# A change to a kernel

A Trainium2 kernel in raw Bass. Each change is traced through the code before it is run; then its result is given, and at the end why.

## The inputs

From the reference program:

~~~python
kernel_name = 'mk_gnn_resnorm_d4_gnn_r64_822c5d'
~~~

The reference program's inputs, by name, type and shape:

~~~text
x: float32 [100000, 64]
src: int32 [25000]
dst: int32 [25000]
edge_attr_32: float32 [25000, 32]
L0_gnn_mW1: float32 [160, 128]
L0_gnn_mb1: float32 [128]
L0_gnn_mW2: float32 [128, 64]
L0_gnn_mb2: float32 [64]
L0_gnn_uW1: float32 [128, 128]
L0_gnn_ub1: float32 [128]
L0_gnn_uW2: float32 [128, 64]
L0_gnn_ub2: float32 [64]
L1_gnn_W: float32 [64, 64]
L1_gnn_b: float32 [64]
L2_gnn_gamma: float32 [64]
L2_gnn_beta: float32 [64]
L3_gnn_W_edge: float32 [128, 64]
L3_gnn_b_edge: float32 [64]
L3_gnn_W_res: float32 [64, 64]
L3_gnn_b_res: float32 [64]
~~~

## The kernel

This version passes the check below. Parts that the changes do not touch are left out, as marked.

~~~python
def build_gnn(nc, x, src, dst, edge_attr, mW1, mb1, mW2, mb2, uW1, ub1, uW2, ub2,
              W1, b1, gamma, beta, W_edge, b_edge, W_res, b_res, out):
    import concourse.bass as bass
    from concourse import mybir
    from contextlib import ExitStack
    f32 = mybir.dt.float32
    i32 = mybir.dt.int32
    ALU = mybir.AluOpType
    ACT = mybir.ActivationFunctionType
    AX = mybir.AxisListType
    N, D = x.shape
    E, DE = edge_attr.shape
    HID = mW1.shape[1]
    P = 125
    D2 = 2 * D
    CT = 4
    CE = CT * P
    NT = E // P
    STEPS = E // (2 * CE)
    R = 8
    BLOCKS = N // (P * R)
    HALF = NT // 2
    PA = 112
    EPS = 1e-5
# ... lines 25 to 31 stand in the diff
    slot_table = nc.dram_tensor("slot_table", (N, 1), f32, kind="Internal").ap()
    same_row = nc.dram_tensor("same_row", (1, E), f32, kind="Internal").ap()
    forget_row = nc.dram_tensor("forget_row", (1, E), f32, kind="Internal").ap()
    gather_view = [t.rearrange("e (k d) -> (e k) d", k=2) for t in tables]
    ctx = ExitStack()
    with ctx:
        def sb(name, shape, dt=f32):
            return ctx.enter_context(nc.sbuf_tensor(name, shape, dt))
        def sem(name):
            return ctx.enter_context(nc.semaphore(name))
        ident = sb("ident", [128, 128])
        ones_row = sb("ones_row", [1, CE])
        ones2 = sb("ones2", [128, 2])
        center2 = sb("center2", [128, 128])
        w_upd_top = sb("w_upd_top", [128, 128])
        w_upd_bot = sb("w_upd_bot", [128, 128])
        w_upd_agg = sb("w_upd_agg", [128, 128])
        w_out_a = sb("w_out_a", [128, 128])
        w_out_b = sb("w_out_b", [128, 128])
# ... lines 51 to 54 left out
        w_gamma = sb("w_gamma", [128, 128])
        w_l2_dense = sb("w_l2_dense", [128, 128])
        w_l3 = sb("w_l3", [128, 128])
# ... lines 58 to 61 left out
        bias = [sb(f"bias_{l}", [128, 8, D]) for l in range(4)]
        bias_raw = sb("bias_raw", [128, 4, D])
        col_mb1 = sb("col_mb1", [128, 1])
        col_ub1 = sb("col_ub1", [128, 1])
# ... lines 66 to 81 left out
        dst_col = sb("dst_col", [P, NT], i32)
        src_col = sb("src_col", [P, NT], i32)
        last_col = sb("last_col", [P, NT], i32)
# ... lines 85 to 100 stand in the diff
        e_val = two("e_val", [P, CT])
        e_slot = two("e_slot", [P, CT])
        e_fix = two("e_fix", [P, CT])
        e_rows = two("e_rows", [P, CT, D2])
        e_src = two("e_src", [P, CT, D2])
        e_attr = two("e_attr", [P, CT, DE])
        e_mask = two("e_mask", [128, CE])
# ... lines 108 to 110 left out
        e_hidS = two("e_hidS", [128, CE])
        e_msg = two("e_msg", [D, CE])
        e_agg = two("e_agg", [128, CE])
        e_deg = two("e_deg", [1, CE])
        e_u = two("e_u", [P, 2 * CT, D])
        e_sq = two("e_sq", [P, 2 * CT, D])
        e_new = two("e_new", [P, 2 * CT, D])
# ... lines 118 to 130 stand in the diff
        ld_i = sem("ld_i")
        k_dve = sem("k_dve")
        k_flags = sem("k_flags")
        k_tr = sem("k_tr")
        k_idx = sem("k_idx")
        k_ready = sem("k_ready")
        flags_out = sem("flags_out")
        slots_clear = sem("slots_clear")
        out_done = sem("out_done")
        def pair(name):
            return [sem(f"{name}_{c}") for c in range(2)]
        slots_set = pair("slots_set")
        slot_idx = pair("slot_idx")
# ... lines 144 to 157 stand in the diff
        prod = pair("prod")
        biased = pair("biased")
        sq = pair("sq")
        summed = pair("summed")
        std = pair("std")
        inv = pair("inv")
        new = pair("new")
# ... lines 165 to 178 stand in the diff
        upd_hid = pair("upd_hid"); upd_relu = pair("upd_relu")
        src_sq = pair("src_sq"); own_sq = pair("own_sq")
        sums = pair("sums"); stat = pair("stat"); raw_std = pair("raw_std"); var_ok = pair("var_ok")
        scaled = pair("scaled"); scaled_tr = pair("scaled_tr"); scaled_T = pair("scaled_T")
# ... lines 183 to 185 left out
        def in_turn(*chains):
            live = list(chains)
            while live:
                for chain in list(live):
                    if next(chain, "end") == "end":
# ... lines 191 to 223 stand in the diff
        def stepper(eng, s, per, t):
            done = [0]
            def step(ins):
                done[0] += 1
                ins.then_inc(s, 1)
                eng.wait_ge(s, per * t + done[0])
            return step
        def rows_dma(eng, o, i, s):
            eng.dma_start(o[0:PA], i[0:PA]).then_inc(s, 16)
            eng.dma_start(o[PA:P], i[PA:P]).then_inc(s, 16)
        def dense_rows(a, n):
            return a[bass.ds(n * (P * R), P * R), :].rearrange("(p r) d -> p r d", r=R)
        def edge_cols(a, t, c):
            return a[0:1, bass.ds(t * (2 * CE) + c * CE, CE)]
        def edge_rows(a, t, c):
            return a[bass.ds(t * (2 * CE) + c * CE, CE), :].rearrange("(j p) d -> p j d", p=P)
        def tile_cols(a, t, c):
            return a[:, bass.ds(t * (2 * CT) + c * CT, CT)]
        @block.sync
        def _(sp):
# ... lines 244 to 270 left out
            ):
                sp.dma_start(o, i).then_inc(ld_w, 16)
            sp.wait_ge(k_flags, 1)
            sp.dma_start(halves(same_row[0, :], 0), same_f[:, :, :]).then_inc(flags_out, 16)
            sp.dma_start(halves(forget_row[0, :], 0), forget_f[:, :, :]).then_inc(flags_out, 16)
            sp.wait_ge(flags_out, 32)
            def load_dense(n):
# ... lines 278 to 290 stand in the diff
                else:
# ... lines 292 to 301 stand in the diff
                rows = e_new[c][:, :, :].rearrange("p (j k) d -> p j (k d)", k=2)
                rows_dma(sp, edge_rows(tables[l], t, c), rows, y.stored[c])
            def step(l, t):
                for c in range(2):
                    load(l, t, c)
                load_dense(base[l] + t)
                if not isinstance(t, int) or t > 0:
# ... lines 309 to 338 stand in the diff
            for c in range(2):
                sp.wait_ge(slots_set[c], 16 * CT * STEPS)
                sp.wait_ge(L[3].stored[c], 16 * CT * STEPS)
            sp.wait_ge(slots_clear, 16)
        @block.gpsimd
        def _(pool):
# ... lines 345 to 352 left out
                pool.memset(w[:, :], 0.0)
            for c in range(2):
                pool.memset(e_agg[c][:, :], 0.0)
# ... lines 356 to 374 stand in the diff
                    ap=e_idx[c][:, k:k + 1], axis=0)).then_inc(s, 16)
            def scatter(table, i, c, k, s):
                pool.indirect_dma_start(out=table, out_offset=bass.IndirectOffsetOnAxis(
                    ap=e_idx[c][:, k:k + 1], axis=0), in_=i, in_offset=None,
                    bounds_check=N - 1, oob_is_err=False).then_inc(s, 16)
            def layer0(t):
                for c in range(2):
# ... lines 382 to 388 stand in the diff
                    for j in range(CT):
                        scatter(slot_table, e_val[c][:, j:j + 1], c, 2 * CT + j, slots_set[c])
# ... lines 391 to 403 stand in the diff
                for c in range(2):
                    again(pool, L[3].stored[c], 16 * CT, t)
                    pool.tensor_copy(e_idx[c][:, CT:2 * CT], tile_cols(last_col, t, c)).then_inc(last_idx[c], 1)
                    pool.wait_ge(last_idx[c], t + 1)
                    pool.wait_ge(new[c], L[3].n0 + t + 1)
# ... lines 409 to 439 left out
        def _(pe):
# ... lines 441 to 447 left out
            def pair_transposes(o, rows, s):
                for q in range(CT):
                    last = pe.transpose(o[:, q * P:(q + 1) * P], rows(q), ident[0:P, 0:P])
                if s is not None:
                    last.then_inc(s, 1)
                return last
            def products(o, width, terms, s):
                for q in range(CT):
                    for k, (a, w) in enumerate(terms):
# ... lines 457 to 485 stand in the diff
                again(pe, biased[c], 1, y.n0 + t)
                pair_transposes(b0, lambda q: e_rows[c][:, q, :], None)
                pe.wait_ge(y.attr[c], 32 * t + 32)
                for q in range(CT):
                    last = pe.transpose(b1[0:DE, q * P:(q + 1) * P], e_attr[c][:, q, :], ident[0:P, 0:P])
                last.then_inc(tr[c], 1)
# ... lines 492 to 503 left out
                pe.matmul(b1[:, 0:CE], w_upd_bot[:, :], e_rowsT[c][:, :], start=True, stop=True).then_inc(upd_hid[c], 1)
# ... lines 505 to 507 left out
            def transpose_sources(y, b1, c, t, width):
                pe.wait_ge(y.got[c], 16 * CT * t + 16 * CT)
                pe.nop(nofuse=True)
                for q in range(CT):
# ... lines 512 to 522 stand in the diff
                pe.wait_ge(scanned[c], y.n0 + t + 1)
                again(pe, biased[c], 1, y.n0 + t)
                products(b0, D2, ((e_agg[c], w_l1[:, :]),), prod[c])
            def layer2(t, c):
                y, (b0, b1) = L[2], e_bank[c]
                again(pe, scaled_T[c], 1, t)
                pe.wait_ge(src_sq[c], t + 1)
                transpose_sources(y, b1, c, t, D2)
# ... lines 531 to 545 stand in the diff
                products(b0, D2, ((e_srcT[c], w_gamma[:, :]),), prod[c])
            def layer3(t, c):
# ... lines 548 to 553 left out
                pe.matmul(b1[0:D, 0:CE], w_xj[:, :], e_srcT[c][:, :], start=True, stop=True)
                pe.matmul(b0[0:D, 0:CE], w_xi[:, :], e_rowsT[c][:, :], start=True, stop=True).then_inc(vz[c], 1)
# ... lines 556 to 562 stand in the diff
            def norm(o_sq, u, var, o_std, biased, squared, summed, stded, k):
                act.wait_ge(biased, k)
                act.activation(o_sq, u, ACT.Square).then_inc(squared, 1)
# ... lines 566 to 597 stand in the diff
                                biased[c], sq[c], summed[c], std[c], y.n0 + t + 1)
            def rows_T(l, t, c):
                act.wait_ge(tr[c], L[l].n0 + t + 1)
                act.activation(e_rowsT[c][:, :], e_bank[c][0][:, 0:CE], ACT.Copy).then_inc(rowsT[c], 1)
            def layer0(t, c):
# ... lines 603 to 605 left out
                act.activation(e_hid[c][:, :], e_bank[c][0][:, 0:CE], ACT.Relu, bias=col_mb1[:, :]).then_inc(msg_relu[c], 1)
# ... lines 607 to 612 left out
                act.activation(e_hidS[c][:, :], e_bank[c][1][:, 0:CE], ACT.Relu, bias=col_ub1[:, :]).then_inc(upd_relu[c], 1)
                yield
                yield from tail(0, t, c, 2 * CT)
            def layer1(t, c):
                yield
                yield from tail(1, t, c, 2 * CT)
# ... lines 619 to 629 stand in the diff
                act.activation(e_srcT[c][:, :], e_bank[c][1][:, 0:CE], ACT.Copy).then_inc(scaled_T[c], 1)
                yield
                yield from tail(2, t, c, 2 * CT)
            def layer3(t, c):
                rows_T(3, t, c)
                yield
                act.wait_ge(z_in[c], t + 1)
# ... lines 637 to 643 stand in the diff
            dve.wait_ge(k_ident, 2)
            dve.wait_ge(ld_i, 16 * 8)
# ... lines 646 to 665 left out
            for h in range(2):
                a, b = h * D, (h + 1) * D
                center(center2[a:b, a:b], ident[a:b, a:b], a, b)
# ... lines 669 to 674 stand in the diff
                for r in range(1, 8):
                    link(dve.tensor_copy(bias[l][:, r, :], bias[l][:, 0, :]))
# ... lines 677 to 681 left out
            dve.engine_nop().then_inc(k_idx, 1)
            dve.engine_nop().then_inc(k_ready, 1)
            def norm(o_var, i_sq, o_inv, i_std, o_new, u, squared, summed, stded, inverted, normed, k):
                dve.wait_ge(squared, k)
                dve.tensor_reduce(o_var, i_sq, AX.X, ALU.add).then_inc(summed, 1)
                dve.wait_ge(stded, k)
                dve.reciprocal(o_inv, i_std).then_inc(inverted, 1)
# ... lines 689 to 730 stand in the diff
                if l == 2:
                    dve.tensor_tensor(e_u[c][:, :, :], e_bank[c][0][0:P, :].rearrange("p (r d) -> p r d", d=D),
                                      e_u[c][:, :, :], ALU.add).then_inc(biased[c], 1)
                    return
                dve.tensor_tensor(e_u[c][:, 0:width, :], e_bank[c][0][0:P, 0:width * D].rearrange("p (r d) -> p r d", d=D),
                                  bias[l][0:P, 0:width, :], ALU.add).then_inc(biased[c], 1)
            def tail(l, t, c):
                y = L[l]
                width = CT if l == 3 else 2 * CT
# ... lines 740 to 762 stand in the diff
                yield
# ... lines 764 to 808 stand in the diff
                yield
                tail(2, t, c)
            def layer3(t, c):
                dve.wait_ge(tr[c], L[3].n0 + t + 1)
# ... lines 813 to 833 stand in the diff
def kernel(**inputs):
    import numpy as _np
# ... lines 836 to 848 left out
~~~

## The check

Each version is built for the chip and then run in the instruction-level simulator with its race detector on. The run must end, and the outputs must be finite and agree with the reference within bounds. A version can fail by a data race, a semaphore race, a deadlock, NaN or inf, wrong values, a read of memory that it has not written, or a refusal by the build. The simulator fills memory that was never written with NaN and refuses most reads of bytes that still belong to an earlier tile. The race detector takes semaphore waits and drains, with what follows from them, as order. Queue order serves between TensorE's matmuls and transposes, except in the row-tile case below; on another engine it does not order a compute instruction's write after an earlier compute instruction's read, whatever the distance. It also counts as data races, when nothing orders them, two engines on one PSUM bank and 32-partition quadrant, reads included; two matmuls from different row tiles of one tiling mode into one bank and quadrant; and two Pool instructions in which different Q7 cores both read or both write the same 16 partitions, the cores being counted from each operand's start partition. A wait on an engine's compute instruction covers its earlier compute instructions. Most reads of SBUF or PSUM bytes last written under another tensor's name are refused, padding included.

## Change 1, to the kernel above

~~~diff
--- before.py
+++ after.py
@@ -25,7 +25,7 @@
     STD_EPS_INV = 1.0 / EPS
     FAR = 1048576.0
     N_LOADS = 23
-    STAT_STEPS = 18
+    STAT_STEPS = 9
     LOW = -3.0e38
     assert BLOCKS == 4 * STEPS and NT == 2 * HALF and D2 == 128 and HID == 128
     tables = [nc.dram_tensor(f"edge_rows_{l}", (E, D2), f32, kind="Internal").ap() for l in range(3)]
@@ -85,16 +85,17 @@
         source_row = sb("source_row", [P, NT], i32)
         edge2_i = sb("edge2_i", [P, NT], i32)
         edge2 = sb("edge2", [P, NT])
+        inv_n = sb("inv_n", [P, NT])
+        inv_n1 = sb("inv_n1", [P, NT])
         d_rows = sb("d_rows", [P, R * D])
-        d_rowsT = [sb(f"d_rowsT{h}", [128, CE]) for h in range(2)]
+        d_rowsT = [sb(f"d_rowsT{l}", [128, CE]) for l in range(4)]
         d_hid = [sb(f"d_hid{h}", [128, CE]) for h in range(2)]
-        d_u = [sb(f"d_u{h}", [P, R, D]) for h in range(2)]
-        d_sq = [sb(f"d_sq{h}", [P, R, D]) for h in range(2)]
-        d_x = [sb(f"d_x{l}", [P, R, D]) for l in range(3)]
-        d_out = sb("d_out", [P, R, D])
-        d_var = [sb(f"d_var{h}", [P, R]) for h in range(2)]
-        d_std = [sb(f"d_std{h}", [P, R]) for h in range(2)]
-        d_inv = [sb(f"d_inv{h}", [P, R]) for h in range(2)]
+        d_u = [sb(f"d_u{l}", [P, R, D]) for l in range(4)]
+        d_sq = [sb(f"d_sq{l}", [P, R, D]) for l in range(4)]
+        d_x = [sb(f"d_x{l}", [P, R, D]) for l in range(4)]
+        d_var = [sb(f"d_var{l}", [P, R]) for l in range(4)]
+        d_std = [sb(f"d_std{l}", [P, R]) for l in range(4)]
+        d_inv = [sb(f"d_inv{l}", [P, R]) for l in range(4)]
         def two(name, shape, dt=f32):
             return [sb(f"{name}{c}", shape, dt) for c in range(2)]
         e_idx = two("e_idx", [P, 3 * CT], i32)
@@ -118,13 +119,10 @@
         e_var = two("e_var", [P, 2 * CT])
         e_std = two("e_std", [P, 2 * CT])
         e_inv = two("e_inv", [P, 2 * CT])
-        e_small = two("e_small", [P, 12, CT])
-        e_mean2 = two("e_mean2", [P, CT, 2])
-        e_rstd2 = two("e_rstd2", [P, CT, 2])
+        e_small = two("e_small", [P, 8, CT])
         bank = [ctx.enter_context(nc.psum_tensor(f"bank{i}", [128, 512], f32)) for i in range(8)]
-        d_bank = bank[0:3]
-        d_bank_b = bank[7]
-        e_bank = [bank[3:5], bank[5:7]]
+        d_bank = bank[0:4]
+        e_bank = [bank[4:6], bank[6:8]]
         k_zero = sem("k_zero")
         k_ident = sem("k_ident")
         ld_w = sem("ld_w")
@@ -144,14 +142,21 @@
         slot_got = pair("slot_got")
         slot_fix = pair("slot_fix")
         src_known = pair("src_known")
+        count_flag = pair("count_flag")
+        count_scan = pair("count_scan")
+        count_col = pair("count_col")
+        count_step = pair("count_step")
         d_load, d_hm, d_relu, d_store = [
             sem(f"dense_{n}") for n in ("loaded", "hidden", "relu", "stored")]
         d_tr, d_ev, d_mm, d_us, d_sqs, d_vs, d_sd, d_iv, d_xs = [
-            pair(f"dense_{n}") for n in ("transposed", "evacuated", "product", "biased", "squared", "summed", "std",
-                                         "inverse", "normed")]
+            [sem(f"dense_{n}{l}") if l != 1 or n not in ("transposed", "evacuated", "product") else None for l in range(4)]
+            for n in ("transposed", "evacuated", "product", "biased", "squared", "summed", "std", "inverse", "normed")]
         class Layer:
             pass
         L = [Layer() for _ in range(4)]
+        idx = pair("idx")
+        flag = pair("flag")
+        own_rows = pair("own_rows")
         tr = pair("tr")
         scanned = pair("scanned")
         rowsT = pair("rowsT")
@@ -165,14 +170,10 @@
         for l, y in enumerate(L):
             y.n0 = l * STEPS
             y.r0 = STEPS if l == 3 else 0
-            y.idx = pair(f"idx{l}")
             y.got = pair(f"got{l}")
-            y.flag = pair(f"flag{l}")
             y.stored = pair(f"stored{l}")
             if l == 0:
                 y.attr = pair("attr0")
-            else:
-                y.rows = pair(f"rows{l}")
         attr_T = pair("attr_T")
         msg_hid = pair("msg_hid"); msg_relu = pair("msg_relu")
         msg_out = pair("msg_out"); msg_sb = pair("msg_sb")
@@ -191,33 +192,24 @@
                         live.remove(chain)
         base = {0: 0, "slots": STEPS, 1: 2 * STEPS, 2: 3 * STEPS}
         def phases(eng, dense, layers, slots):
-            a, b = dense
-            def step0(t):
-                n = base[0] + t
-                if isinstance(t, int):
-                    in_turn(layers[0](t, 0), layers[0](t, 1), a(n))
-                else:
-                    in_turn(layers[0](t, 0), layers[0](t, 1), a(n), b(n - 1))
-            def step_slots(t):
-                n = base["slots"] + t
-                if slots is not None:
-                    slots(t)
-                in_turn(a(n), b(n - 1))
-            def step1(t):
-                n = base[1] + t
-                in_turn(layers[1](t, 0), layers[1](t, 1), a(n), b(n - 1))
-            def step2(t):
-                n = base[2] + t
-                in_turn(layers[2](t, 0), layers[2](t, 1), a(n), b(n - 1))
-            def step3(t):
-                if isinstance(t, int):
-                    in_turn(layers[3](t, 0), layers[3](t, 1), b(BLOCKS - 1))
-                else:
-                    in_turn(layers[3](t, 0), layers[3](t, 1))
-            for step in (step0, step_slots, step1, step2, step3):
-                step(0)
-                with eng.Fori(1, STEPS) as t:
-                    step(t)
+            def dense_at(n):
+                return [dense[l](n - l) for l in range(4) if not isinstance(n, int) or 0 <= n - l < BLOCKS]
+            def run(first, peeled, step):
+                for t in range(peeled):
+                    step(first, t)
+                with eng.Fori(peeled, STEPS) as t:
+                    step(first, t)
+            def layer_step(l):
+                def step(first, t):
+                    in_turn(layers[l](t, 0), layers[l](t, 1), *(dense_at(first + t) if l < 3 or isinstance(t, int) else ()))
+                return step
+            def slots_step(first, t):
+                in_turn(slots(t, 0), slots(t, 1), *dense_at(first + t))
+            run(base[0], 3, layer_step(0))
+            run(base["slots"], 1, slots_step)
+            run(base[1], 1, layer_step(1))
+            run(base[2], 1, layer_step(2))
+            run(BLOCKS, 3, layer_step(3))
         def again(eng, s, per, t):
             if not isinstance(t, int) or t > 0:
                 eng.wait_ge(s, per * t)
@@ -278,13 +270,13 @@
                 again(sp, d_tr[0], 1, n)
                 rows_dma(sp, d_rows[:, :].rearrange("p (r d) -> p r d", r=R), dense_rows(x, n), d_load)
             def store_dense(n):
-                sp.wait_ge(d_xs[1], 2 * n + 2)
-                rows_dma(sp, dense_rows(out, n), d_out, d_store)
+                sp.wait_ge(d_xs[3], n + 1)
+                rows_dma(sp, dense_rows(out, n), d_x[3], d_store)
             def load(l, t, c):
                 y = L[l]
                 again(sp, scanned[c], 1, y.n0 + t)
-                flag = forget_row if l == 3 else same_row
-                sp.dma_start(e_mask[c][:, :], edge_cols(flag, t, c)[0, :].partition_broadcast(128)).then_inc(y.flag[c], 16)
+                flags = forget_row if l == 3 else same_row
+                sp.dma_start(e_mask[c][:, :], edge_cols(flags, t, c)[0, :].partition_broadcast(128)).then_inc(flag[c], 16)
                 if l == 0:
                     again(sp, tr[c], 1, t)
                     rows_dma(sp, e_attr[c], edge_rows(edge_attr, t, c), y.attr[c])
@@ -292,10 +284,10 @@
                     if l == 1:
                         again(sp, biased[c], 1, y.n0 + t)
                     elif l == 2:
-                        again(sp, scaled[c], 1, t)
+                        again(sp, scaled_tr[c], 1, t)
                     else:
                         again(sp, tr[c], 1, y.n0 + t)
-                    rows_dma(sp, e_rows[c], edge_rows(tables[l - 1], t, c), y.rows[c])
+                    rows_dma(sp, e_rows[c], edge_rows(tables[l - 1], t, c), own_rows[c])
             def store(l, t, c):
                 y = L[l]
                 sp.wait_ge(new[c], y.n0 + t + 1)
@@ -309,30 +301,38 @@
                     for c in range(2):
                         store(l, t - 1, c)
                 if l > 0 or not isinstance(t, int):
-                    store_dense(base[l] + t - 2)
+                    store_dense(base[l] + t - 4)
             def after_layer(l):
                 for c in range(2):
                     store(l, STEPS - 1, c)
                 for c in range(2):
                     sp.wait_ge(L[l].stored[c], 32 * STEPS)
-            step(0, 0)
-            step(0, 1)
-            with sp.Fori(2, STEPS) as t:
+            def slots_step(t):
+                for c in range(2):
+                    again(sp, count_scan[c], 1, t)
+                    sp.dma_start(e_mask[c][0:1, :], edge_cols(same_row, t, c)).then_inc(count_flag[c], 16)
+                load_dense(base["slots"] + t)
+                store_dense(base["slots"] + t - 4)
+            for t in range(4):
+                step(0, t)
+            with sp.Fori(4, STEPS) as t:
                 step(0, t)
             after_layer(0)
-            with sp.Fori(0, STEPS) as t:
-                load_dense(base["slots"] + t)
-                store_dense(base["slots"] + t - 2)
+            slots_step(0)
+            with sp.Fori(1, STEPS) as t:
+                slots_step(t)
+            for c in range(2):
+                sp.wait_ge(count_scan[c], STEPS)
             for l in (1, 2):
                 step(l, 0)
                 with sp.Fori(1, STEPS) as t:
                     step(l, t)
                 after_layer(l)
-            for c in range(2):
-                load(3, 0, c)
-            store_dense(BLOCKS - 2)
-            store_dense(BLOCKS - 1)
-            with sp.Fori(1, STEPS) as t:
+            for t in range(4):
+                for c in range(2):
+                    load(3, t, c)
+                store_dense(BLOCKS - 4 + t)
+            with sp.Fori(4, STEPS) as t:
                 for c in range(2):
                     load(3, t, c)
             sp.wait_ge(d_store, 32 * BLOCKS)
@@ -356,19 +356,17 @@
                 pool.memset(e_srcT[c][:, :], 0.0)
                 pool.memset(e_hid[c][:, :], 0.0)
                 pool.memset(e_deg[c][:, :], 0.0)
-                pool.memset(e_mean2[c][:, :, :], 0.0)
-                pool.memset(e_rstd2[c][:, :, :], STD_EPS_INV)
             pool.memset(ident[:, :], 0.0).then_inc(k_zero, 1)
             pool.iota(edge2_i[:, :], pattern=[[2 * P, NT]], base=0, channel_multiplier=2).then_inc(k_ident, 1)
             pool.wait_ge(k_zero, 1)
             pool.affine_select(out=ident[:, :], in_=ident[:, :], compare_op=ALU.not_equal, fill=1.0, base=0,
                                pattern=[[-1, 128]], channel_multiplier=1).then_inc(k_ident, 1)
             pool.wait_ge(k_idx, 1)
-            def copy_idx(c, t, s, parts):
+            def copy_idx(c, t, s, n, parts):
                 for k, table in enumerate(parts):
                     last = pool.tensor_copy(e_idx[c][:, k * CT:(k + 1) * CT], tile_cols(table, t, c))
                 last.then_inc(s, 1)
-                pool.wait_ge(s, t + 1)
+                pool.wait_ge(s, n + 1)
                 pool.nop(nofuse=True)
             def gather(o, table, c, k, s):
                 pool.indirect_dma_start(out=o, out_offset=None, in_=table, in_offset=bass.IndirectOffsetOnAxis(
@@ -382,7 +380,7 @@
                     again(pool, tr[c], 1, t)
                     again(pool, slots_set[c], 16 * CT, t)
                     pool.tensor_copy(e_val[c][:, :], tile_cols(edge2, t, c))
-                    copy_idx(c, t, L[0].idx[c], (dst_col, src_col, last_col))
+                    copy_idx(c, t, idx[c], t, (dst_col, src_col, last_col))
                     for j in range(CT):
                         gather(e_rows[c][:, j, 0:D], x, c, j, L[0].got[c])
                         gather(e_rows[c][:, j, D:D2], x, c, CT + j, L[0].got[c])
@@ -391,13 +389,13 @@
             def slots(t):
                 for c in range(2):
                     again(pool, src_known[c], 1, t)
-                    copy_idx(c, t, slot_idx[c], (src_col,))
+                    copy_idx(c, t, slot_idx[c], t, (src_col,))
                     for j in range(CT):
                         gather(e_slot[c][:, j:j + 1], slot_table, c, j, slot_got[c])
             def sources(l, t):
                 for c in range(2):
                     again(pool, tr[c], 1, L[l].n0 + t)
-                    copy_idx(c, t, L[l].idx[c], (source_row,))
+                    copy_idx(c, t, idx[c], L[l].n0 + t, (source_row,))
                     for j in range(CT):
                         gather(e_src[c][:, j, 0:D], gather_view[l - 1], c, j, L[l].got[c])
             def results(t):
@@ -457,29 +455,40 @@
                         last = pe.matmul(o[0:P, q * width:(q + 1) * width], a[:, q * P:(q + 1) * P], w,
                                          start=k == 0, stop=k == len(terms) - 1)
                 last.then_inc(s, 1)
-            def dense_a(n):
-                b = d_bank
+            def dense0(n):
+                b0, b1 = d_bank[0:2]
                 pe.wait_ge(d_load, 32 * n + 32)
-                again(pe, d_us[0], 2, n)
-                pair_transposes(b[0], lambda q: d_rows[:, q * D2:(q + 1) * D2], d_tr[0])
+                again(pe, d_relu, 1, n)
+                pair_transposes(b1, lambda q: d_rows[:, q * D2:(q + 1) * D2], d_tr[0])
                 yield
                 pe.wait_ge(d_ev[0], n + 1)
-                pe.matmul(b[1][:, 0:CE], w_upd_top[:, :], d_rowsT[0][:, :], start=True, stop=True)
-                pe.matmul(b[2][:, 0:CE], w_upd_bot[:, :], d_rowsT[0][:, :], start=True, stop=True).then_inc(d_hm, 1)
+                again(pe, d_us[0], 1, n)
+                pe.matmul(b0[:, 0:CE], w_upd_top[:, :], d_rowsT[0][:, :], start=True, stop=True)
+                pe.matmul(b1[:, 0:CE], w_upd_bot[:, :], d_rowsT[0][:, :], start=True, stop=True).then_inc(d_hm, 1)
                 yield
                 pe.wait_ge(d_relu, n + 1)
-                products(b[0], D2, ((d_hid[0], w_out_a[:, :]), (d_hid[1], w_out_b[:, :]), (d_rowsT[0], center2[:, :])), d_mm[0])
-            def dense_b(n):
-                for k, w in ((1, w_l2_dense), (2, w_l3)):
-                    pe.wait_ge(*((d_xs[0], 2 * n + 2) if k == 1 else (d_xs[1], 2 * n + 1)))
-                    if k == 1:
-                        again(pe, d_us[1], 2, n)
-                    pair_transposes(d_bank_b, lambda q: d_x[k][:, 2 * q:2 * q + 2, :].rearrange("p r d -> p (r d)"), d_tr[1])
-                    yield
-                    pe.wait_ge(d_ev[1], 2 * n + k)
-                    products(d_bank_b, D2, ((d_rowsT[1], w[:, :]),), d_mm[1])
-                    yield
-                    yield
+                products(b0, D2, ((d_hid[0], w_out_a[:, :]), (d_hid[1], w_out_b[:, :]), (d_rowsT[0], center2[:, :])), d_mm[0])
+            def dense1(n):
+                yield
+            def dense_linear(n, l, w):
+                pe.wait_ge(d_xs[l - 1], n + 1)
+                again(pe, d_us[l], 1, n)
+                pair_transposes(d_bank[l], lambda q: d_x[l - 1][:, 2 * q:2 * q + 2, :].rearrange("p r d -> p (r d)"), d_tr[l])
+                yield
+                pe.wait_ge(d_ev[l], n + 1)
+                products(d_bank[l], D2, ((d_rowsT[l], w[:, :]),), d_mm[l])
+            def dense2(n):
+                return dense_linear(n, 2, w_l2_dense)
+            def dense3(n):
+                return dense_linear(n, 3, w_l3)
+            def counts(t, c):
+                yield
+                pe.wait_ge(count_scan[c], t + 1)
+                again(pe, count_step[c], 4, t)
+                for q in range(CT):
+                    last = pe.matmul(e_bank[c][1][0:P, q:q + 1], e_deg[c][0:1, q * P:(q + 1) * P],
+                                     ones_row[0:1, 0:1], start=True, stop=True)
+                last.then_inc(count_col[c], 1)
             def layer0(t, c):
                 y, (b0, b1) = L[0], e_bank[c]
                 pe.wait_ge(y.got[c], 32 * CT * t + 32 * CT)
@@ -512,11 +521,13 @@
                     last = pe.transpose(b1[0:width, q * P:(q + 1) * P], e_src[c][:, q, 0:width], ident[0:P, 0:P])
                 last.then_inc(tr[c], 1)
             def transpose_rows(y, b0, c, t):
-                pe.wait_ge(y.rows[c], 32 * t + 32)
+                pe.wait_ge(own_rows[c], 32 * (y.n0 - STEPS + t) + 32)
                 again(pe, biased[c], 1, y.n0 + t)
                 pair_transposes(b0, lambda q: e_rows[c][:, q, :], None)
             def layer1(t, c):
                 y, (b0, b1) = L[1], e_bank[c]
+                if isinstance(t, int):
+                    pe.wait_ge(count_step[c], 4 * STEPS)
                 again(pe, scanned[c], 1, y.n0 + t)
                 transpose_sources(y, b1, c, t, D)
                 yield
@@ -531,15 +542,12 @@
                 yield
                 pe.wait_ge(scanned[c], y.n0 + t + 1)
                 for q in range(CT):
-                    pe.matmul(b1[0:P, 2 * q:2 * q + 2], e_agg[c][:, q * P:(q + 1) * P], ones2[:, :], start=True, stop=True)
-                for q in range(CT):
-                    last = pe.matmul(b1[0:P, 2 * CT + q:2 * CT + q + 1], e_deg[c][0:1, q * P:(q + 1) * P],
-                                     ones_row[0:1, 0:1], start=True, stop=True)
+                    last = pe.matmul(b1[0:P, 2 * q:2 * q + 2], e_agg[c][:, q * P:(q + 1) * P], ones2[:, :], start=True, stop=True)
                 last.then_inc(sums[c], 1)
                 yield
                 yield
                 pe.wait_ge(scaled[c], t + 1)
-                pair_transposes(b1, lambda q: e_sq[c][:, 2 * q:2 * q + 2, :].rearrange("p r d -> p (r d)"), scaled_tr[c])
+                pair_transposes(b1, lambda q: e_rows[c][:, q, :], scaled_tr[c])
                 yield
                 pe.wait_ge(scaled_T[c], t + 1)
                 again(pe, biased[c], 1, y.n0 + t)
@@ -556,7 +564,7 @@
                 yield
                 pe.wait_ge(z_relu[c], t + 1)
                 products(b0, D, ((e_rowsT[c], w_l3[:, 0:D]), (e_hid[c], center2[:, 0:D])), prod[c])
-            phases(pe, (dense_a, dense_b), (layer0, layer1, layer2, layer3), None)
+            phases(pe, (dense0, dense1, dense2, dense3), (layer0, layer1, layer2, layer3), counts)
         @block.scalar
         def _(act):
             act.wait_ge(k_ready, 1)
@@ -566,32 +574,34 @@
                 yield
                 act.wait_ge(summed, k)
                 act.activation(o_std, var, ACT.Sqrt, bias=col_eps[0:P, :], scale=1.0 / D).then_inc(stded, 1)
-            def norm_d(h, n, k):
-                return norm(d_sq[h][:, :, :], d_u[h][:, :, :], d_var[h][:, :], d_std[h][:, :],
-                            d_us[h], d_sqs[h], d_vs[h], d_sd[h], 2 * n + k)
-            def evacuate(b, h, k):
-                act.wait_ge(d_tr[h], k)
-                act.activation(d_rowsT[h][:, :], b[:, 0:CE], ACT.Copy).then_inc(d_ev[h], 1)
-            def dense_a(n):
-                again(act, d_mm[0], 1, n)
-                evacuate(d_bank[0], 0, n + 1)
+            def dense_norm(l, n):
+                return norm(d_sq[l][:, :, :], d_u[l][:, :, :], d_var[l][:, :], d_std[l][:, :],
+                            d_us[l], d_sqs[l], d_vs[l], d_sd[l], n + 1)
+            def evacuate(b, l, n):
+                again(act, d_mm[l], 1, n)
+                act.wait_ge(d_tr[l], n + 1)
+                act.activation(d_rowsT[l][:, :], b[:, 0:CE], ACT.Copy).then_inc(d_ev[l], 1)
+            def dense0(n):
+                evacuate(d_bank[1], 0, n)
                 yield
                 act.wait_ge(d_hm, n + 1)
                 for h in range(2):
-                    last = act.activation(d_hid[h][:, :], d_bank[1 + h][:, 0:CE], ACT.Relu, bias=col_ub1[:, :])
+                    last = act.activation(d_hid[h][:, :], d_bank[h][:, 0:CE], ACT.Relu, bias=col_ub1[:, :])
                 last.then_inc(d_relu, 1)
                 yield
-                yield from norm_d(0, n, 1)
-                yield from norm_d(0, n, 2)
-            def dense_b(n):
-                again(act, d_mm[1], 2, n)
-                evacuate(d_bank_b, 1, 2 * n + 1)
-                yield
-                yield from norm_d(1, n, 1)
-                yield
-                evacuate(d_bank_b, 1, 2 * n + 2)
-                yield
-                yield from norm_d(1, n, 2)
+                yield from dense_norm(0, n)
+            def dense1(n):
+                yield from dense_norm(1, n)
+            def dense2(n):
+                evacuate(d_bank[2], 2, n)
+                yield
+                yield from dense_norm(2, n)
+            def dense3(n):
+                evacuate(d_bank[3], 3, n)
+                yield
+                yield from dense_norm(3, n)
+            def counts(t, c):
+                yield
             def tail(l, t, c, width):
                 y = L[l]
                 yield from norm(e_sq[c][:, 0:width, :], e_u[c][:, 0:width, :], e_var[c][:, 0:width], e_std[c][:, 0:width],
@@ -619,11 +629,11 @@
             def layer2(t, c):
                 act.wait_ge(L[2].got[c], 16 * CT * t + 16 * CT)
                 act.activation(e_src[c][:, :, D:D2], e_src[c][:, :, 0:D], ACT.Square).then_inc(src_sq[c], 1)
-                act.wait_ge(L[2].rows[c], 32 * t + 32)
+                act.wait_ge(own_rows[c], 32 * (L[2].n0 - STEPS + t) + 32)
                 act.activation(e_u[c][:, 0:CT, :], e_rows[c][:, :, 0:D], ACT.Square).then_inc(own_sq[c], 1)
                 yield
                 act.wait_ge(var_ok[c], t + 1)
-                act.activation(e_small[c][:, 10, :], e_small[c][:, 6, :], ACT.Sqrt).then_inc(raw_std[c], 1)
+                act.activation(e_small[c][:, 7, :], e_small[c][:, 6, :], ACT.Sqrt).then_inc(raw_std[c], 1)
                 yield
                 yield
                 act.wait_ge(scaled_tr[c], t + 1)
@@ -637,7 +647,7 @@
                 act.activation(e_hid[c][0:D, :], e_msg[c][:, :], ACT.Relu, bias=col_be[:, :]).then_inc(z_relu[c], 1)
                 yield
                 yield from tail(3, t, c, CT)
-            phases(act, (dense_a, dense_b), (layer0, layer1, layer2, layer3), None)
+            phases(act, (dense0, dense1, dense2, dense3), (layer0, layer1, layer2, layer3), counts)
         @block.vector
         def _(dve):
             link = stepper(dve, k_dve, 0, 0)
@@ -669,6 +679,8 @@
                 link(dve.tensor_tensor(w_raw[a:b, 3, :], w_raw[a:b, 2, :], ident[a:b, a:b], ALU.add))
                 center(w_l3[a:b, a:b], w_raw[a:b, 3, :], a, b)
                 link(dve.tensor_scalar(w_gamma[a:b, a:b], center2[a:b, a:b], col_gamma[a:b, :], None, ALU.mult))
+                if h == 1:
+                    link(dve.tensor_scalar(w_gamma[a:b, a:b], w_gamma[a:b, a:b], STD_EPS_INV, None, ALU.mult))
                 link(dve.tensor_scalar(w_l2_dense[a:b, a:b], center2[a:b, a:b], row_mean[a:b, 2:3], None, ALU.mult))
             for l in range(4):
                 center(bias[l][:, 0, :], bias_raw[:, l, :], 0, 128)
@@ -689,42 +701,44 @@
                 dve.wait_ge(inverted, k)
                 width = u.shape[1]
                 dve.tensor_tensor(o_new, u, o_inv.unsqueeze(2).to_broadcast([P, width, D]), ALU.mult).then_inc(normed, 1)
-            def norm_d(h, n, k, o_new):
-                norm(d_var[h][:, :], d_sq[h][:, :, :], d_inv[h][:, :], d_std[h][:, :], o_new, d_u[h][:, :, :],
-                     d_sqs[h], d_vs[h], d_sd[h], d_iv[h], d_xs[h], 2 * n + k)
-            def add_bias(h, a, l):
-                dve.tensor_tensor(d_u[h][:, :, :], a, bias[l][0:P, :, :], ALU.add).then_inc(d_us[h], 1)
-            def from_psum(b, h, k, l):
-                dve.wait_ge(d_mm[h], k)
-                add_bias(h, b[0:P, :].rearrange("p (r d) -> p r d", d=D), l)
-            def dense_a(n):
-                yield
-                yield
-                from_psum(d_bank[0], 0, n + 1, 0)
-                yield
-                norm_d(0, n, 1, d_x[0][:, :, :])
-                dve.wait_ge(d_xs[0], 2 * n + 1)
-                add_bias(0, d_x[0][:, :, :], 1)
-                yield
-                again(dve, d_tr[1], 2, n)
-                norm_d(0, n, 2, d_x[1][:, :, :])
-            def dense_b(n):
-                yield
-                from_psum(d_bank_b, 1, 2 * n + 1, 2)
-                yield
-                norm_d(1, n, 1, d_x[2][:, :, :])
-                yield
-                yield
-                from_psum(d_bank_b, 1, 2 * n + 2, 3)
+            def dense_norm(l, n):
+                norm(d_var[l][:, :], d_sq[l][:, :, :], d_inv[l][:, :], d_std[l][:, :], d_x[l][:, :, :], d_u[l][:, :, :],
+                     d_sqs[l], d_vs[l], d_sd[l], d_iv[l], d_xs[l], n + 1)
+            def from_psum(b, l, n):
+                dve.wait_ge(d_mm[l], n + 1)
+                dve.tensor_tensor(d_u[l][:, :, :], b[0:P, :].rearrange("p (r d) -> p r d", d=D),
+                                  bias[l][0:P, :, :], ALU.add).then_inc(d_us[l], 1)
+            def dense0(n):
+                yield
+                yield
+                from_psum(d_bank[0], 0, n)
+                yield
+                again(dve, d_us[1], 1, n)
+                dense_norm(0, n)
+            def dense1(n):
+                dve.wait_ge(d_xs[0], n + 1)
+                dve.tensor_tensor(d_u[1][:, :, :], d_x[0][:, :, :], bias[1][0:P, :, :], ALU.add).then_inc(d_us[1], 1)
+                yield
+                again(dve, d_tr[2], 1, n)
+                dense_norm(1, n)
+            def dense2(n):
+                yield
+                from_psum(d_bank[2], 2, n)
+                yield
+                again(dve, d_tr[3], 1, n)
+                dense_norm(2, n)
+            def dense3(n):
+                yield
+                from_psum(d_bank[3], 3, n)
                 yield
                 again(dve, d_store, 32, n)
-                norm_d(1, n, 2, d_out[:, :, :])
+                dense_norm(3, n)
             def bias_rows(l, t, c):
                 y = L[l]
                 width = CT if l == 3 else 2 * CT
                 dve.wait_ge(prod[c], y.n0 + t + 1)
                 if l == 1:
-                    dve.wait_ge(y.rows[c], 32 * t + 32)
+                    dve.wait_ge(own_rows[c], 32 * (y.n0 - STEPS + t) + 32)
                     dve.tensor_tensor(e_u[c][:, :, :], e_bank[c][0][0:P, :].rearrange("p (r d) -> p r d", d=D),
                                       e_rows[c][:, :, :].rearrange("p q (k d) -> p (q k) d", k=2), ALU.add).then_inc(biased[c], 1)
                     return
@@ -740,23 +754,22 @@
                 again(dve, y.stored[c], 16 * CT if l == 3 else 32, t)
                 norm(e_var[c][:, 0:width], e_sq[c][:, 0:width, :], e_inv[c][:, 0:width], e_std[c][:, 0:width],
                      e_new[c][:, 0:width, :], e_u[c][:, 0:width, :], sq[c], summed[c], std[c], inv[c], new[c], y.n0 + t + 1)
-            def scan(l, t, c, o, i, before, rows, op0, op1, last):
+            def scan(l, t, c, o, i, before, rows, op0, op1):
                 y = L[l]
-                dve.wait_ge(y.flag[c], 16 * t + 16)
+                dve.wait_ge(flag[c], 16 * (y.n0 + t) + 16)
                 if c == 1:
                     dve.wait_ge(scanned[0], y.n0 + t + 1)
                 else:
                     again(dve, scanned[1], 1, y.n0 + t)
-                ins = dve.tensor_tensor_scan(o[0:rows, :], e_mask[c][0:rows, :], i, before[0:rows, CE - 1:CE], op0, op1)
-                if last:
-                    ins.then_inc(scanned[c], 1)
+                dve.tensor_tensor_scan(o[0:rows, :], e_mask[c][0:rows, :], i, before[0:rows, CE - 1:CE],
+                                       op0, op1).then_inc(scanned[c], 1)
             def layer0(t, c):
                 dve.wait_ge(tr[c], L[0].n0 + t + 1)
                 dve.tensor_copy(e_srcT[c][0:DE, :], e_bank[c][1][0:DE, 0:CE]).then_inc(attr_T[c], 1)
                 yield
                 yield
                 dve.wait_ge(msg_sb[c], t + 1)
-                scan(0, t, c, e_agg[c], e_msg[c][:, :], e_agg[1 - c], D, ALU.mult, ALU.add, True)
+                scan(0, t, c, e_agg[c], e_msg[c][:, :], e_agg[1 - c], D, ALU.mult, ALU.add)
                 yield
                 yield
                 bias_rows(0, t, c)
@@ -764,45 +777,37 @@
                 tail(0, t, c)
             def layer1(t, c):
                 dve.wait_ge(tr[c], L[1].n0 + t + 1)
-                scan(1, t, c, e_agg[c], e_bank[c][1][0:D, 0:CE], e_agg[1 - c], D, ALU.mult, ALU.add, True)
+                scan(1, t, c, e_agg[c], e_bank[c][1][0:D, 0:CE], e_agg[1 - c], D, ALU.mult, ALU.add)
                 yield
                 bias_rows(1, t, c)
                 yield
                 tail(1, t, c)
             def layer2(t, c):
                 dve.wait_ge(tr[c], L[2].n0 + t + 1)
-                scan(2, t, c, e_deg[c], ones_row[:, :], e_deg[1 - c], 1, ALU.mult, ALU.add, False)
-                scan(2, t, c, e_agg[c], e_bank[c][1][:, 0:CE], e_agg[1 - c], D2, ALU.mult, ALU.add, True)
-                yield
-                m = e_small[c]
+                scan(2, t, c, e_agg[c], e_bank[c][1][:, 0:CE], e_agg[1 - c], D2, ALU.mult, ALU.add)
+                yield
+                own, own2, s1, s2, mean, prod1, var, dev = [e_small[c][:, k, :] for k in range(8)]
                 step = stepper(dve, stat[c], STAT_STEPS, t)
-                step(dve.tensor_reduce(m[:, 8, :], e_rows[c][:, :, 0:D], AX.X, ALU.add))
+                step(dve.tensor_reduce(own, e_rows[c][:, :, 0:D], AX.X, ALU.add))
                 dve.wait_ge(own_sq[c], t + 1)
-                step(dve.tensor_reduce(m[:, 9, :], e_u[c][:, 0:CT, :], AX.X, ALU.add))
+                step(dve.tensor_reduce(own2, e_u[c][:, 0:CT, :], AX.X, ALU.add))
                 dve.wait_ge(sums[c], t + 1)
                 got = e_bank[c][1][0:P, 0:2 * CT].rearrange("p (q k) -> p q k", k=2)
-                step(dve.tensor_tensor(m[:, 2, :], got[:, :, 0], m[:, 8, :], ALU.add))
-                step(dve.tensor_tensor(m[:, 3, :], got[:, :, 1], m[:, 9, :], ALU.add))
-                step(dve.tensor_scalar(m[:, 0, :], e_bank[c][1][0:P, 2 * CT:3 * CT], float(D), float(D), ALU.mult, ALU.add))
-                step(dve.reciprocal(m[:, 1, :], m[:, 0, :]))
-                step(dve.tensor_tensor(m[:, 4, :], m[:, 2, :], m[:, 1, :], ALU.mult))
-                step(dve.tensor_copy(e_mean2[c][:, :, 0], m[:, 4, :]))
-                step(dve.tensor_tensor(m[:, 5, :], m[:, 0, :], m[:, 4, :], ALU.mult))
-                step(dve.tensor_tensor(m[:, 5, :], m[:, 5, :], m[:, 4, :], ALU.mult))
-                step(dve.tensor_tensor(m[:, 6, :], m[:, 3, :], m[:, 5, :], ALU.subtract))
-                step(dve.tensor_scalar(m[:, 7, :], m[:, 0, :], -1.0, None, ALU.add))
-                step(dve.reciprocal(m[:, 7, :], m[:, 7, :]))
-                step(dve.tensor_tensor(m[:, 6, :], m[:, 6, :], m[:, 7, :], ALU.mult))
-                dve.tensor_scalar(m[:, 6, :], m[:, 6, :], 0.0, None, ALU.max).then_inc(var_ok[c], 1)
-                yield
+                dve.tensor_tensor(s2, got[:, :, 1], own2, ALU.add)
+                step(dve.tensor_tensor(s1, got[:, :, 0], own, ALU.add))
+                step(dve.tensor_tensor(mean, s1, tile_cols(inv_n, t, c), ALU.mult))
+                step(dve.tensor_tensor(prod1, s1, mean, ALU.mult))
+                step(dve.tensor_tensor(var, s2, prod1, ALU.subtract))
+                dve.scalar_tensor_tensor(var, var, 0.0, tile_cols(inv_n1, t, c), ALU.max, ALU.mult).then_inc(var_ok[c], 1)
+                dve.tensor_tensor(e_u[c][:, :, :], e_rows[c][:, :, :].rearrange("p q (k d) -> p (q k) d", k=2),
+                                  bias[2][0:P, :, :], ALU.add)
+                yield
+                wide = lambda a: a.unsqueeze(2).to_broadcast([P, CT, D])
+                step(dve.tensor_tensor(e_rows[c][:, :, 0:D], e_rows[c][:, :, 0:D], wide(mean), ALU.subtract))
                 dve.wait_ge(raw_std[c], t + 1)
-                step(dve.tensor_scalar(m[:, 10, :], m[:, 10, :], EPS, None, ALU.add))
-                step(dve.reciprocal(e_rstd2[c][:, :, 0], m[:, 10, :]))
-                rows = e_rows[c][:, :, :].rearrange("p q (k d) -> p (q k) d", k=2)
-                wide = lambda a: a[:, :, :].rearrange("p q k -> p (q k)").unsqueeze(2).to_broadcast([P, 2 * CT, D])
-                step(dve.tensor_tensor(e_u[c][:, :, :], rows, bias[2][0:P, :, :], ALU.add))
-                step(dve.tensor_tensor(e_sq[c][:, :, :], rows, wide(e_mean2[c]), ALU.subtract))
-                dve.tensor_tensor(e_sq[c][:, :, :], e_sq[c][:, :, :], wide(e_rstd2[c]), ALU.mult).then_inc(scaled[c], 1)
+                step(dve.tensor_scalar(dev, dev, EPS, None, ALU.add))
+                step(dve.reciprocal(dev, dev))
+                dve.tensor_tensor(e_rows[c][:, :, 0:D], e_rows[c][:, :, 0:D], wide(dev), ALU.mult).then_inc(scaled[c], 1)
                 yield
                 yield
                 bias_rows(2, t, c)
@@ -813,21 +818,36 @@
                 dve.tensor_copy(e_srcT[c][0:D, :], e_bank[c][1][0:D, 0:CE]).then_inc(srcT3[c], 1)
                 yield
                 dve.wait_ge(vz[c], t + 1)
-                scan(3, t, c, e_agg[c], e_bank[c][1][0:D, 0:CE], e_agg[1 - c], D, ALU.add, ALU.max, True)
+                scan(3, t, c, e_agg[c], e_bank[c][1][0:D, 0:CE], e_agg[1 - c], D, ALU.add, ALU.max)
                 dve.wait_ge(scanned[c], L[3].n0 + t + 1)
                 dve.tensor_tensor(e_msg[c][:, :], e_bank[c][0][0:D, 0:CE], e_agg[c][0:D, :], ALU.add).then_inc(z_in[c], 1)
                 yield
                 bias_rows(3, t, c)
                 yield
                 tail(3, t, c)
-            def know_sources(t):
-                for c in range(2):
-                    dve.wait_ge(slot_got[c], 16 * CT * t + 16 * CT)
-                    step = stepper(dve, slot_fix[c], 2, t)
-                    step(dve.tensor_scalar(e_fix[c][:, :], tile_cols(edge2, t, c), 2.0, None, ALU.add))
-                    step(dve.scalar_tensor_tensor(e_fix[c][:, :], e_slot[c][:, :], 0.0, e_fix[c][:, :], ALU.is_lt, ALU.mult))
-                    dve.tensor_tensor(tile_cols(source_row, t, c), e_slot[c][:, :], e_fix[c][:, :], ALU.add).then_inc(src_known[c], 1)
-            phases(dve, (dense_a, dense_b), (layer0, layer1, layer2, layer3), know_sources)
+            def counts(t, c):
+                dve.wait_ge(count_flag[c], 16 * t + 16)
+                if c == 1:
+                    dve.wait_ge(count_scan[0], t + 1)
+                else:
+                    again(dve, count_scan[1], 1, t)
+                again(dve, count_col[c], 1, t)
+                dve.tensor_tensor_scan(e_deg[c][:, :], e_mask[c][0:1, :], ones_row[:, :], e_deg[1 - c][:, CE - 1:CE],
+                                       ALU.mult, ALU.add).then_inc(count_scan[c], 1)
+                yield
+                dve.wait_ge(slot_got[c], 16 * CT * t + 16 * CT)
+                step = stepper(dve, slot_fix[c], 2, t)
+                step(dve.tensor_scalar(e_fix[c][:, :], tile_cols(edge2, t, c), 2.0, None, ALU.add))
+                step(dve.scalar_tensor_tensor(e_fix[c][:, :], e_slot[c][:, :], 0.0, e_fix[c][:, :], ALU.is_lt, ALU.mult))
+                dve.tensor_tensor(tile_cols(source_row, t, c), e_slot[c][:, :], e_fix[c][:, :], ALU.add).then_inc(src_known[c], 1)
+                dve.wait_ge(count_col[c], t + 1)
+                n, n1 = e_small[c][:, 0, :], e_small[c][:, 1, :]
+                step = stepper(dve, count_step[c], 4, t)
+                step(dve.tensor_scalar(n, e_bank[c][1][0:P, 0:CT], float(D), float(D), ALU.mult, ALU.add))
+                step(dve.tensor_scalar(n1, n, -1.0, None, ALU.add))
+                step(dve.reciprocal(tile_cols(inv_n, t, c), n))
+                step(dve.reciprocal(tile_cols(inv_n1, t, c), n1))
+            phases(dve, (dense0, dense1, dense2, dense3), (layer0, layer1, layer2, layer3), counts)
 _INS = ['x', 'src', 'dst', 'edge_attr_32', 'L0_gnn_mW1', 'L0_gnn_mb1', 'L0_gnn_mW2', 'L0_gnn_mb2', 'L0_gnn_uW1',
         'L0_gnn_ub1', 'L0_gnn_uW2', 'L0_gnn_ub2', 'L1_gnn_W', 'L1_gnn_b', 'L2_gnn_gamma', 'L2_gnn_beta',
         'L3_gnn_W_edge', 'L3_gnn_b_edge', 'L3_gnn_W_res', 'L3_gnn_b_res']
~~~

### Trace

1. Hunks in order.
- `STAT_STEPS` 18 to 9.
- New `inv_n`, `inv_n1`; `d_rowsT`, `d_u`, `d_sq`, `d_var`, `d_std`, `d_inv` go from two to four; `d_x[3]` replaces `d_out`.
- `e_small` 12 to 8 planes; `e_mean2`, `e_rstd2` go; `d_bank` = banks 0-3, `e_bank` = 4-5 and 6-7.
- `count_*` pairs; dense semaphores per layer; `idx`, `flag`, `own_rows` shared over layers.
- `phases`: four dense stages, stage l on block n - l.
- SP: loads, stores four blocks late, `slots_step` loading `e_mask[c][0:1]`.
- Pool: two memsets go; `copy_idx` takes a count.
- PE: `dense0`..`dense3`, `counts`, layer 2 transposes `e_rows`.
- ACT: four dense stages, sqrt into plane 7.
- DVE: `w_gamma` lower half times 1/EPS, dense stages, in-place layer 2 scaling, degree counts moved to the slots phase.

2. Step counts. Layer 2's stepped instructions: own, own2, s1, mean, prod1, var, subtract, add EPS, reciprocal: 9, equal to `STAT_STEPS`. The unstepped `s2` precedes s1, whose wait covers it. `count_step` has 4 per trip, matching `4 * STEPS`.

3. Pipeline bounds. n=0 runs dense0(0); n=1 adds dense1(0); n=2 dense2(0); n=3 onward all four. The four phases give n = 0..4*STEPS-1 = BLOCKS-1. Layer 3 peels 3: t=0 runs stages 1-3 on B-1, B-2, B-3; t=1 runs stages 2, 3; t=2 runs dense3(B-1). Later trips get `()`. Every block passes each stage once.

4. Stores. dense3(n-3) in step n waits `d_store` for blocks up to n-4. SP in step n stores n-4 after loads whose waits refer to earlier steps; that store waits `d_xs[3] >= n-3`, met in step n-1. Layer 0 peels four trips without a store, so trip 4 stores block 0. Layer 3 stores B-4..B-1, and the final `32 * BLOCKS` is met. The peeling suits any STEPS well above 4.

5. Does a dense round wait on a later round? PE dense0: transpose r0, hidden r1, product r2; ACT: evacuate r0, relu r1, square r2, sqrt r3; DVE: bias r2, norm r3. Stage 1: DVE adds r0, norms r1; ACT squares r0, sqrt r1. Stages 2 and 3: PE r0, r1; ACT r0 evacuate, r1 square, r2 sqrt; DVE r1 bias, r2 norm. DVE's r1 norm of stage 1 stalls until ACT's r1 sqrt; before it ACT's r1 needs `d_hm` from PE r1 and layer work. In layer 1 that is `biased`, which DVE makes earlier in r1; in layer 2 `var_ok`, also earlier; in layer 3 `z_in`, likewise. In layer 0 DVE's r2 gives `scanned`, which PE's update matmuls consume; part of ACT's layer 0 is left out. No printed cycle.

6. Dense buffers. `d_x[0]` is rewritten after `again(dve, d_us[1], 1, n)`, `d_x[1]` after `d_tr[2]`, `d_x[2]` after `d_tr[3]`. `d_rowsT[l]` waits `d_mm[l]`. Bank 1: transposes wait `d_relu`, matmuls wait `d_ev[0]`; bank 0 waits `d_us[0]`, products wait `d_relu`. Banks 2, 3 wait `d_us[l]`, then `d_ev[l]`. The indices set to None (stage 1's transposed, evacuated, product) are never used.

7. Is `d_u[2]` overwritten by DVE without a wait on its own last read? That read is in r2 of the previous step, before dense0's r3 norm; dense1's `dve.wait_ge(d_xs[0], n + 1)` at r0 waits on that later instruction, covering the read. At layer 3's t=1 and t=2 dense1 is gone, but layer 3's r1 has `dve.wait_ge(scanned[c], ...)`, on a DVE instruction issued after it. Closed; stages 0, 1 and 3 go the same way.

8. `e_mask` in slots. At t=0 `again` emits nothing; does the DMA meet layer 0's last scan? `after_layer(0)` stores wait `new[c] >= STEPS`, a later DVE instruction. Before layer 1 SP waits `count_scan[c] >= STEPS`. Closed.

9. Counts. `e_deg[1]` starts at the pool memset, covered by `dve.wait_ge(k_ident, 2)`. Scan c=0 waits `count_scan[1] >= t`, c=1 waits `count_scan[0] >= t+1`, both wait `count_col[c] >= t` for the PE read. PE writes columns 0..3 of `e_bank[c][1]` after `count_step >= 4t`; at t=0 `count_scan` follows layer 0's DVE work, which waited `prod`. Layer 1 waits `count_step >= 4*STEPS` before reusing that bank. Column q, partition p is edge q*125+p, as in `tile_cols`. Four separate columns, each start=True, accumulate nothing, so the bank-wide clearing of written bits in the Trainium skill's PSUM page does no harm.

10. Shared semaphores. `flag` waits 16*(l*STEPS+t)+16, one load per step: consistent. `own_rows` starts at layer 1 with n0 = STEPS, giving 32*t+32, then continues. Each load waits on a consumer of the previous one, or on `after_layer` at a boundary. `idx` counts t, then STEPS+t, 2*STEPS+t, 3*STEPS+t. No increments mix.

11. Layer 2's first reduce reads `e_rows[c]` with no `own_rows` wait on DVE. For c=0, the r0 wait on `tr[1]` follows `src_sq[1]`, issued on ACT after its wait for `own_rows[0]`. For c=1, DVE first waited `sums[0]`; PE issued that after dense0's r0 wait on `d_load`, whose DMA SP issued after `e_rows[1]`. The Trainium skill's DMA page says the increment is strongly ordered behind earlier writes of that SDMA engine, and the 112-row piece uses all 16. Landed before the read.

12. In-place scaling. The unsignalled `e_u` add reads `e_rows`; the r2 subtract overwrites it. Is the write ordered after that read? For c=0, chain 1's r1 `stat[1]` waits are on later DVE instructions and cover the add. For c=1, chain 0's r2 `stat[0]` waits come before chain 1's subtract. ACT's read is covered by `own_sq`. PE reads after `scaled`; the next load waits `scaled_tr >= t`, and at t=0 `after_layer(1)` covers.

13. Values. `max(var,0)*1/(n-1)` equals the former order. s1*mean equals n*mean². Subtracting zero and scaling the source half by 1/EPS moves into `w_gamma`'s h=1 block; the residual still uses unscaled rows since the `e_u` add precedes the subtract. Plane 7 is written by ACT before DVE reads it. Planes 0 and 1 serve counts only before layer 2.

14. Resources. All eight banks are split once. SBUF grows by about 12 KiB plus two [P, NT] tiles; the total cannot be formed. Semaphores rise by 7: 22 removed, 14 added, 15 more dense ones.

15. Nothing found fails. The riskiest new access is the in-place write of `e_rows`, closed by the other chain's `stat` waits. Left-out lines and the unseen totals are the residue; the forecast is a pass.

Verdict before the run: it passes the check (chance of passing: 83 in 100).

### Result

The version failed with a data race.

~~~text
RaceCondition: Single-core race (core 0)
READ(e_u1) without proper synchronization with prior op WRITE(e_u1) which is Activation instruction #1437, but this READ is only synchronized with Activation instructions through #1433.
Prior Instruction I-3081 : ACT Activation wait:S[own_rows_1]>=R[Activation_tmp_3074] out=[dt.float32@e_u1_set:[[512, 125], [1, 256]]] in=[dt.float32@e_rows1_set:[[512, 125], [128, 4], [1, 64]], 0, 1, 0] func=ActivationFunctionType.Square  update:S[own_sq_1]++1
Current Instruction I-4142 : DVE TensorTensor wait:S[inv_1]>=51 out=[dt.float32@e_new1_set:[[512, 125], [1, 512]]] in=[dt.float32@e_u1_set:[[512, 125], [1, 512]], dt.float32@e_inv1_set:[[8, 125], [1, 8], [0, 64]]] op=AluOpType.mult  update:S[new_1]++1
~~~

## Trying a fix

The reader, DVE I-4142, is the last multiply of layer 2's `tail`; its fixed count 51 fits the peeled t=0, `2 * STEPS + 1`. The writer I-3081 (ACT #1437) takes its count from a register, so it is the looped t=1 `ACT.Square` into `e_u[1]`. ACT overwrites `e_u1` before DVE has read it: ACT's last tail wait is `summed[1]`, incremented before that multiply, and neither `got` nor `own_rows` follows `new[1]`. Formerly `dense_b`'s second `norm_d` on ACT, in the tails' last round, waited for a DVE reduce issued after both tails. The four dense stages end by r3, so that cover is gone. For c=0, `summed[1]` still covers. The square must wait for the previous step's `new[c]`; there it restores exactly the missing order. No other printed place shows the slip.

~~~diff
--- before.py
+++ after.py
@@ -631,4 +631,5 @@
                 act.activation(e_src[c][:, :, D:D2], e_src[c][:, :, 0:D], ACT.Square).then_inc(src_sq[c], 1)
                 act.wait_ge(own_rows[c], 32 * (L[2].n0 - STEPS + t) + 32)
+                act.wait_ge(new[c], L[2].n0 + t)
                 act.activation(e_u[c][:, 0:CT, :], e_rows[c][:, :, 0:D], ACT.Square).then_inc(own_sq[c], 1)
                 yield
~~~

`new[c]` counts one per step over the layers, so `L[2].n0 + t` is reached by the previous step's multiply, and at t=0 by layer 1's last. That multiply needs only ACT work of its own step and an older store, so no cycle arises. The next increment follows ACT's later `std`, so the wait races with none. The risk left is a fault in later layer 2 steps, layer 3 or the values, which the run had not reached. Chance of passing: 84 in 100.

The patched version deadlocked.

~~~text
DeadlockException: Deadlock detected!
simulate(): machine quiescent with 10 timeline(s) still parked — deadlock:
  Core 0: DVE waits for PL, PL waits for SP, SP waits for DVE.
  The program has branches, so an instruction said to be still to come may never run.
  Core 0: DVE is stuck at I-4426 (EventSemaphore, just before kernel.py:699): stored3_0 (Sem209) is 0 and must be >= 64. PL I-1255 (DMACopy, kernel.py:375) would add 16, but comes 3 instructions after I-1249, where PL is stuck; 11 more instructions would add to it.
  Core 0: PL is stuck at I-1249 (TensorCopy, kernel.py:404): dense_stored (Sem133) is 3168 and must be >= 3200. SP I-622 (DMACopy, kernel.py:224) would add 16, but comes 6 instructions after I-612, where SP is stuck; 1 more instruction would add to it.
[cut]
~~~

### A second try, on top of the first

The first fault is gone: the run is past it, in layer 3, and meets a deadlock that the race hid. DVE waits in the t=1 tail for `stored3_0` >= 64, the scatters of t=0. Pool's first `results` copy waits for `dense_stored` >= 3200, which is 32 * 100 blocks; it stands at 3168, 99 blocks. SP still has the last store ahead, and it needs `dense3(BLOCKS - 1)`, which `run(BLOCKS, 3, layer_step(3))` puts in t=2, behind DVE's t=1 tail. SP also loads t=3 before that store. The drain must end before t=1's tail, and SP's last stores must not stand behind loads for t=2 or later. Pool's wait must stay, since its scatters follow the dense stores. Back-to-back `dense3` rounds also need `d_xs[l]` before `d_u[l]` is rewritten.

~~~diff
--- before.py
+++ after.py
@@ -210,5 +210,9 @@
             run(base[1], 1, layer_step(1))
             run(base[2], 1, layer_step(2))
-            run(BLOCKS, 3, layer_step(3))
+            layer_step(3)(BLOCKS, 0)
+            for k in range(1, 3):
+                in_turn(*dense_at(BLOCKS + k))
+            with eng.Fori(1, STEPS) as t:
+                layer_step(3)(BLOCKS, t)
         def again(eng, s, per, t):
             if not isinstance(t, int) or t > 0:
@@ -329,9 +333,11 @@
                     step(l, t)
                 after_layer(l)
-            for t in range(4):
+            for t in range(2):
                 for c in range(2):
                     load(3, t, c)
                 store_dense(BLOCKS - 4 + t)
-            with sp.Fori(4, STEPS) as t:
+            store_dense(BLOCKS - 2)
+            store_dense(BLOCKS - 1)
+            with sp.Fori(2, STEPS) as t:
                 for c in range(2):
                     load(3, t, c)
@@ -707,4 +713,5 @@
                      d_sqs[l], d_vs[l], d_sd[l], d_iv[l], d_xs[l], n + 1)
             def from_psum(b, l, n):
+                again(dve, d_xs[l], 1, n)
                 dve.wait_ge(d_mm[l], n + 1)
                 dve.tensor_tensor(d_u[l][:, :, :], b[0:P, :].rearrange("p (r d) -> p r d", d=D),
~~~

After t=0 the last two dense rounds run alone, and SP's loads for t=1 need only t=0's scan and transposes, so all 100 stores can land before DVE enters t=1. The wait on `d_xs[l]` orders each rewrite of `d_u[l]` and `d_inv[l]` in stages 0, 2 and 3 after DVE's previous multiply, which stands earlier in its program. Left open are the later layer 3 trips, Pool's left-out order of gathers and scatters, and the values. Chance of passing: 84 in 100.

The patched version passed the check.

The passing run confirms both cures: the square waits for the previous tail, and the dense drain ends before layer 3's second trip. The patched version was not run on a chip. Given up are ACT's overlap with that tail and the drain's with two trips. "must not stand behind loads for t=2 or later" is too strong by one trip: the last store could stand behind the loads for t=2, which wait only for t=1's scans and transposes, but not behind those for t=3, which wait for scans that DVE issues after its t=1 tail. The `d_xs[l]` wait was not tested alone.

## Why change 1 failed

A scratch write by one engine has to wait for another engine's last read of the old contents. In the old kernel the same square had that order only from ACT's closing dense `Sqrt`, an unrelated chain.

The second rule: a drain may not be placed behind an instruction that waits, through another engine, for that drain. Layer 3's scatters follow the dense stores, as Pool's wait in the message shows; its line is left out. The second tail waits for the first trip's scatters. The old `step3` finished the last dense block in its first trip, whose tail has no such wait.

A chip would be exposed to the race too: the Trainium skill's overview says engines run in parallel, ordered only by semaphores, and calls unsynchronised access a real hazard. Squared rows could enter the output.

The trace in hindsight. No step tested ACT's write of `e_u`. Step 12 considered `e_u` only as the target of DVE's add and said of ACT's square only "ACT's read is covered by `own_sq`"; the write by that same instruction was passed over. Step 10 checked each shared load against "a consumer of the previous one", which guards `e_rows`, not the square's destination.

Step 5 had already listed the dense rounds. Asking which ACT wait follows chain 1's final multiply would have given none.

The second fault was missed in steps 3 to 5. Step 3 rightly found the drain spread over three trips of layer 3, but step 4 wrongly called the final `32 * BLOCKS` met without asking what stands in front of the last block on DVE. Step 5 looked for a wait on a later round within a trip, not on a later trip. Pool's wait is on a left-out line, but the old finish of all blocks in the first trip was visible in the diff.

Step 15's "Nothing found fails" is therefore an incomplete finding, and the in-place write of `e_rows` was not the riskiest access. Step 14's semaphore count recounts correctly: 22 removed, 14 and 15 added.

To carry over. When a change shortens or reorders interleaved chains, check every scratch write into a shared buffer in the next trip against the last read of the previous trip: the order may have come only from a wait in an unrelated chain that used to finish last. When it lengthens a pipeline, check that its drain is not placed behind a wait that needs the drain's last result.
